# A change to a kernel

A Trainium2 kernel in Tile. Each change is traced through the code before it is run; then its result is given, and at the end why.

## The kernel

This version passes the check below. Parts that the changes do not touch are left out, as marked.

~~~python
import itertools
from contextlib import ExitStack
import concourse.bass as bass
import concourse.tile as tile
from concourse import mybir
from concourse.bass import ts
from concourse.masks import make_identity
from concourse._compat import with_exitstack
F32 = mybir.dt.float32
BF16 = mybir.dt.bfloat16
AF = mybir.ActivationFunctionType
ALU = mybir.AluOpType
AX = mybir.AxisListType
PSUM = bass.MemoryType.PSUM
P = 128
EPS = 1e-5
BIG = 3.0e38
EXP_LN = "natural_log_exp_and_others"
HALF = 1.5e38
@with_exitstack
def attn_moe_block(
    ctx: ExitStack,
# ... lines 23 to 42 left out
):
    nc = tc.nc
    B, T, D = x.shape
    NT = T // P
    QC = 256
    TQ = QC // P
    NQ = T // QC
    BC = 512
    NB = T // BC
    TB = BC // P
    NH = wq.shape[1] // P
    L = wk_up.shape[0]
    G = wk_down.shape[1] // L
    R = NH // G
    scale = float(P) ** -0.5
    E, _, MI = w_gate.shape
    A, _, AI = anchor_w_gate.shape
    SI = shared_w_gate.shape[1]
    NG, TOPG, TOPK = 4, 2, 6
    EG = E // NG
    EC = P // MI
    AC = P // AI
    EH, AH = EG // EC, A // NG // AC
    NC = EH + AH
    GW = EG + A // NG
    assert AH == 1 and EG * MI == EH * P and GW * NG == E + A
    SL = 256
    JL = SL // P
    parts = [(b, t, TB) for b in range(B) for t in range(0, NT, TB)]
    NTS = TB * len(parts)
    NS = TOPG * NTS * P // SL + NG - 1
    full_after = [-(-(TOPG * n * TB * P - NG * (SL - 1)) // SL) for n in (2, 3)]
    ROW = D + E + A + NG
    const = ctx.enter_context(tc.tile_pool(name="const", bufs=1))
    work = ctx.enter_context(tc.tile_pool(name="work", bufs=2))
    small = ctx.enter_context(tc.tile_pool(name="small", bufs=2))
    psum = ctx.enter_context(tc.tile_pool(name="psum", bufs=1, space=PSUM))
    def bank(name, dtype=F32):
        return psum.tile([P, 2048 // mybir.dt.size(dtype)], dtype, tag="s", name=name, bufs=7)
    def acc(name):
        return psum.tile([P, 512], F32, tag="o", name=name, bufs=1)
    x_sb = [const.tile([P, NT, D], F32, name=f"x{b}") for b in range(B)]
    xr = [x[b].rearrange("(t p) d -> p t d", p=P) for b in range(B)]
    wq_sb = work.tile([P, NH, P], F32, tag="wide", name="wq_sb", bufs=3)
    wkup_sb = const.tile([L, P], F32, name="wkup_sb")
    wvup_sb = const.tile([L, P], F32, name="wvup_sb")
    wkd_sb = const.tile([P, G, L], F32, name="wkd_sb")
    wvd_sb = const.tile([P, G * L], F32, name="wvd_sb")
    wo_sb = const.tile([P, NH, D], F32, name="wo_sb")
    gw_sb = const.tile([E, D], F32, name="gw_sb")
    bias_sb = const.tile([P, E], F32, name="bias_sb")
    half = NT // 2
    nc.sync.dma_start(out=x_sb[0][:, 0:half, :], in_=xr[0][:, 0:half, :])
    nc.scalar.dma_start(out=wkup_sb, in_=wk_up)
# ... lines 97 to 101 left out
    nc.sync.dma_start(out=wkd_sb, in_=wk_down.rearrange("d (g l) -> d g l", l=L))
    nc.sync.dma_start(out=x_sb[0][:, half:NT, :], in_=xr[0][:, half:NT, :])
    nc.sync.dma_start(out=wvd_sb, in_=wv_down)
    nc.sync.dma_start(out=wvup_sb, in_=wv_up)
# ... lines 106 to 109 left out
    dram = ctx.enter_context(tc.tile_pool(name="dram", bufs=1, space=bass.MemoryType.DRAM))
    wgu = dram.tile([NG, P, 2, NC * P], F32, name="wgu")
# ... lines 112 to 119 left out
                in_=aw[ts(g, AC), :, :].rearrange("a h i -> h a i"),
            )
    wd_sb = const.tile([P, NG * NC, D], F32, name="wd_sb")
    for g in range(NG):
        nc.sync.dma_start(
            out=wd_sb[:, g * NC : g * NC + EH, :],
            in_=w_down[ts(g, EG), :, :].rearrange("(c e) i h -> (e i) c h", e=EC),
        )
        nc.sync.dma_start(
            out=wd_sb[:, g * NC + EH, :], in_=anchor_w_down[ts(g, AC), :, :].rearrange("a i h -> (a i) h")
        )
    sgu_sb = const.tile([P, 2 * SI], F32, name="sgu_sb")
    nc.sync.dma_start(out=sgu_sb[:, 0:SI], in_=shared_w_gate)
    nc.sync.dma_start(out=sgu_sb[:, SI : 2 * SI], in_=shared_w_up)
    swd_sb = const.tile([2 * SI, D], F32, name="swd_sb")
    nc.sync.dma_start(out=swd_sb[SI : 2 * SI, :], in_=shared_w_down)
    placed = dram.tile([NS * SL, ROW], F32, name="placed")
    results = dram.tile([NTS * P * TOPG + NS * SL, D], F32, name="results")
    cw_slots = [dram.tile([E + A, SL], F32, name=f"cw_slot{i}") for i in range(NS)]
    nc.scalar.preload_act_table_set(EXP_LN)
    ones = const.tile([P, P], BF16, name="ones")
    nc.gpsimd.memset(ones, 1.0)
    ident = const.tile([P, P], F32, name="ident")
    make_identity(nc, ident)
    minus_half = const.tile([P, 1], F32, name="minus_half")
    nc.gpsimd.memset(minus_half, -0.5)
    ident_bf = const.tile([P, P], BF16, name="ident_bf")
    nc.gpsimd.tensor_copy(ident_bf, ident)
    later = const.tile([P, P], BF16, name="later")
    nc.gpsimd.memset(later, 0.0)
    nc.gpsimd.affine_select(
        out=later, in_=later, compare_op=ALU.is_ge, fill=-BIG, base=0,
        pattern=[[-1, P]], channel_multiplier=1,
    )
    NU = G * NQ
    neg_parts = []
    for i in range(3):
        t = const.tile([P, TQ, R, L], BF16, name=f"parts{i}")
        nc.gpsimd.memset(t, 0.0)
        neg_parts.append(t)
    rep = const.tile([P, L], F32, name="rep")
    nc.gpsimd.tensor_tensor(rep, ident[:, 0:L], ident[:, L : 2 * L], ALU.add)
    for k in range(2, P // L):
        nc.gpsimd.tensor_tensor(rep, rep, ident[:, k * L : (k + 1) * L], ALU.add)
    ones32 = const.tile([P, L], F32, name="ones32")
    nc.gpsimd.memset(ones32, 1.0)
    before = const.tile([P, P], BF16, name="before")
    nc.gpsimd.memset(before, 1.0)
    nc.gpsimd.affine_select(
        out=before, in_=before, compare_op=ALU.is_ge, fill=0.0, base=-1,
        pattern=[[1, P]], channel_multiplier=-1,
    )
    number = const.tile([1, NS], F32, name="number")
    for i in range(NS):
        nc.gpsimd.memset(number[:, i : i + 1], float(i))
    zero = const.tile([P, D + E + A], F32, name="zero")
    nc.gpsimd.memset(zero, 0.0)
    spare_i, spare = (
        work.tile([P, JL * ROW], dtype, tag="got", name=name, bufs=3)[:, 0 : NS * JL * NG].rearrange(
            "p (k g) -> p k g", g=NG
        )
        for dtype, name in ((mybir.dt.int32, "spare_i"), (F32, "spare"))
    )
    nc.gpsimd.iota(
        spare_i, [[P, NS * JL], [0, NG]], base=NTS * P * TOPG, channel_multiplier=1
    )
    nc.gpsimd.tensor_copy(spare, spare_i)
    step_by = const.tile([1, len(parts), NG], F32, name="step_by")
    nc.gpsimd.memset(step_by, 1.0)
    nc.gpsimd.memset(step_by[:, :, 0:1], float(1 - NG))
    nc.gpsimd.memset(step_by[:, 0:1, 0:1], 0.0)
    step_by = step_by.rearrange("p k g -> p (k g)")
    by_place = placed.rearrange("(k p) c -> p k c", p=P)
    nc.sync.dma_start(
        out=by_place[:, :, 0 : D + E + A],
        in_=zero.unsqueeze(1).to_broadcast([P, NS * JL, D + E + A]),
    )
    nc.sync.dma_start(out=by_place[:, :, D + E + A : ROW], in_=spare)
    token_i = const.tile([P, NTS], mybir.dt.int32, name="token_i")
    nc.gpsimd.iota(token_i, [[TOPG * P, NTS]], base=0, channel_multiplier=TOPG)
    token_row = const.tile([P, NTS], F32, name="token_row")
    nc.gpsimd.tensor_copy(token_row, token_i)
    E_ = mybir.EngineType
    ctx.enter_context(tc.manual_schedule(engines={E_.PE, E_.DVE, E_.Activation, E_.Pool, E_.SP}))
    loaded = [EXP_LN]
    def tables(name):
        if name != loaded[0]:
            nc.scalar.preload_act_table_set(name)
            loaded[0] = name
    side, ends, moves = [], [], []
    wakes, now = {}, 0
    HOP = 2
    def tick():
        nonlocal now
        now += 1
        for queue in (ends, moves, side):
            for piece in list(queue):
                if wakes.get(piece, 0) > now:
                    continue
                gap = next(piece, queue)
                if gap is queue:
                    queue.remove(piece)
                elif gap != 0:
                    wakes[piece] = now + (gap or 1)
                    break
    upT = const.tile([P, 2 * L + E], F32, name="upT")
    wkupT, wvupT, gwT = upT[:, 0:L], upT[:, L : 2 * L], upT[:, 2 * L : 2 * L + E]
    aq = const.tile([P, G, R * L], F32, name="aq")
    ao = const.tile([P, G, D], F32, name="ao")
    wkr = const.tile([P, G, R, L], F32, name="wkr")
    def fold_queries():
        pt = bank("pt_up")
        nc.tensor.transpose(pt[:, 0:L], wkup_sb, ident[0:L, 0:L])
        nc.vector.tensor_copy(wkupT, pt[:, 0:L])
        wqT = work.tile([P, NH, P], F32, tag="wide", name="wqT", bufs=3)
        for g in range(G):
            heads = range(g * R, (g + 1) * R)
            pt = bank("pt_wq")
            for i, h in enumerate(heads):
                nc.tensor.transpose(pt[:, ts(i, P)], wq_sb[:, h, :], ident)
            nc.scalar.copy(wqT[:, g * R : (g + 1) * R, :].rearrange("p h d -> p (h d)"), pt)
            yield
        for g in range(G):
            pa = bank("pa")
            for i in range(R):
                nc.tensor.matmul(
                    pa[:, ts(i, L)], lhsT=wqT[:, g * R + i, :], rhs=wkupT, start=True, stop=True
                )
            nc.scalar.mul(aq[:, g, :], pa[:, 0 : R * L], scale)
            yield
    def awake(n):
        idle = bank("idle")
        for _ in range(n):
            nc.tensor.matmul(
                idle, lhsT=ones, rhs=ones.unsqueeze(1).to_broadcast([P, 4, P]),
                start=True, stop=True,
            )
    def fold_values():
        pt = bank("pt_up2")
        nc.tensor.transpose(pt[:, 0:L], wvup_sb, ident[0:L, 0:L])
        nc.tensor.transpose(pt[:, L : L + E], gw_sb, ident[0:E, 0:E])
        nc.scalar.copy(upT[:, L : 2 * L + E], pt[:, 0 : L + E])
        yield
        pa = bank("pao")
        for g in range(G):
            for r in range(R):
                nc.tensor.matmul(
                    pa[ts(r, L), ts(g, D)], lhsT=wvupT, rhs=wo_sb[:, g * R + r, :],
                    start=True, stop=True,
                )
        nc.scalar.copy(ao.rearrange("p g c -> p (g c)"), pa[:, 0 : G * D])
        yield
    class Norm:
        def __init__(self, n, name):
            self.n = n
            for k, shape in (("st", [P, n, 6]), ("mv", [P, n, 2]), ("v", [P, n]), ("r0", [P, n]), ("t", [P, n]),
                             ("rs", [P, n]), ("nb", [P, n])):
                setattr(self, k, small.tile(shape, F32, tag=f"{k}{n}", name=f"{k}_{name}", bufs=3))
            self.var = self.mv[:, :, 1]
        def stats(self, srcs, first=0):
            for i, s in enumerate(srcs, first):
                nc.vector.bn_stats(self.st[:, i, :], s)
            for i in range(first, first + len(srcs)):
                nc.vector.bn_aggr(self.mv[:, i, :], self.st[:, i, :])
        def root(self):
            eng, v, t, r0 = nc.gpsimd, self.v, self.t, self.r0
            eng.tensor_scalar(v, self.var, EPS, None, ALU.add)
            eng.tensor_tensor(r0, v, minus_half.to_broadcast([P, self.n]), ALU.pow)
            eng.tensor_tensor(t, r0, r0, ALU.mult)
            eng.tensor_tensor(t, t, v, ALU.mult)
            eng.tensor_scalar(t, t, -0.5, 1.5, ALU.mult, ALU.add)
            eng.tensor_tensor(self.rs, r0, t, ALU.mult)
            eng.tensor_tensor(t, self.mv[:, :, 0], self.rs, ALU.mult)
            eng.tensor_scalar(self.nb, t, -1.0, None, ALU.mult)
        def apply(self, dst, src, i):
            nc.vector.tensor_scalar(
                dst, src, self.mv[:, i, 0:1], self.rs[:, i : i + 1], ALU.subtract, ALU.mult
            )
        def apply_act(self, dst, src, i):
            nc.scalar.activation(
                dst, src, AF.Identity, bias=self.nb[:, i : i + 1], scale=self.rs[:, i : i + 1]
            )
    def transposed(src, dst, name):
        pt = bank(f"pt_{name}")
        for i in range(4):
            nc.tensor.transpose(pt[:, ts(i, P)], src[:, i, :], ident)
        nc.scalar.copy(dst, pt)
    qkv = []
    for b in range(B):
        qT = work.tile([P, G, T], F32, tag="qT", name=f"qT{b}", bufs=2)
        kT = work.tile([P, G, T], F32, tag="kT", name=f"kT{b}", bufs=2)
        v = work.tile([P, NT, G * L], F32, tag="v", name=f"v{b}", bufs=2)
        qkv.append((qT, kT, v))
    projected = {}
    def project(b, c):
        qT, kT, v = qkv[b]
        xn = work.tile([P, TB, D], F32, tag="xn", name=f"xn{b}{c}", bufs=4)
        tiles = range(c * TB, (c + 1) * TB)
        norm = Norm(TB, f"in{b}{c}")
        norm.stats([x_sb[b][:, t, :] for t in tiles])
        yield b * HOP or 1
        norm.root()
        yield b * HOP or 1
        for i, t in enumerate(tiles):
            (norm.apply_act if b else norm.apply)(xn[:, i, :], x_sb[b][:, t, :], i)
        yield b * HOP or 1
        xnT = work.tile([P, BC], F32, tag="xnT", name=f"xnT{b}{c}")
        transposed(xn, xnT, f"xn{b}{c}")
        yield b * HOP or 1
        for g in range(G):
            for w, dst in (
                (wkr[:, g, :, :].rearrange("p r l -> p (r l)"), kT), (aq[:, g, :], qT),
            ):
                pp = bank(f"pp{b}")
                nc.tensor.matmul(pp, lhsT=w, rhs=xnT, start=True, stop=True)
                nc.scalar.copy(dst[:, g, ts(c, BC)], pp)
            projected[b, c] = g
            yield
        pv = bank(f"pvl{b}")
        for i in range(TB):
            nc.tensor.matmul(
                pv[:, ts(i, G * L)], lhsT=xnT[:, ts(i, P)], rhs=wvd_sb, start=True, stop=True
            )
        nc.scalar.copy(
            v[:, c * TB : (c + 1) * TB, :].rearrange("p t c -> p (t c)"), pv[:, 0 : TB * G * L]
        )
        projected[b, c] = G
        yield
# ... lines 348 to 353 left out
    def segments(q):
        tiles = [(j, (q * TQ + j + 1) * P) for j in range(TQ)]
        found = [[(j, 0, min(n, BC))] for j, n in tiles]
        found += [[(j, BC, n)] for j, n in tiles if n > BC]
        found.sort(key=lambda part: part[0][1] - part[0][2])
        while len(found) > q + 1:
            found[-2:] = [found[-2] + found[-1]]
        assert all(sum(k1 - k0 for _, k0, k1 in part) <= BC for part in found)
        return found
    def maxima(u):
        b, g, q = u
        qT, kT, _ = qkv[b]
        nm = small.tile([P, 2, TQ, R], F32, tag="nm", name=f"nm{b}{g}{q}", bufs=4)
        for i, part in enumerate(segments(q)):
            banks = [bank(f"sm{b}{g}{q}{i}") for _ in range(R)]
            at = 0
            ends = []
            for j, k0, k1 in part:
                qt = q * TQ + j
                for r in range(R):
                    nc.tensor.matmul(
                        banks[r][:, at : at + k1 - k0], lhsT=qT[ts(r, L), g, ts(qt, P)],
                        rhs=kT[ts(r, L), g, k0:k1], start=(at == 0), stop=False,
                        skip_group_check=True,
                    )
                at += k1 - k0
                if k1 == (qt + 1) * P:
                    ends.append(at)
            for r in range(R):
                for end in ends:
                    nc.tensor.matmul(
                        banks[r][:, end - P : end], lhsT=ident_bf, rhs=later, start=False,
                        stop=True, skip_group_check=True,
                    )
            for r in range(R):
                at = 0
                for j, k0, k1 in part:
                    nc.vector.tensor_reduce(
                        nm[:, k0 // BC, j, r : r + 1], banks[r][:, at : at + k1 - k0], AX.X,
                        ALU.max, negate=True,
                    )
                    at += k1 - k0
            if i == q:
                if (q + 1) * QC > BC:
                    nc.vector.tensor_tensor(nm[:, 0, :, :], nm[:, 0, :, :], nm[:, 1, :, :], ALU.min)
                split(u, nm[:, 0, :, :])
            yield
    def split(u, m0):
        parts = neg_parts[units.index(u) % len(neg_parts)]
        for k in range(3):
            part = parts[:, :, :, k]
            nc.gpsimd.tensor_copy(part, m0)
            if k < 2:
                nc.gpsimd.tensor_tensor(m0, m0, part, ALU.subtract)
    def turn(u):
        b, g, q = u
        parts = neg_parts[units.index(u) % len(neg_parts)]
        pt = bank(f"pm{b}{g}{q}", BF16)
        for i, j in enumerate((*range(TQ), TQ - 1)):
            nc.tensor.transpose(
                pt[:, ts(i, P)], parts[:, j, :, :].rearrange("p r l -> p (r l)"), ident_bf
            )
        mT = work.tile([P, QC + P], BF16, tag="mT", name=f"mT{b}{g}{q}", bufs=6)
        nc.vector.tensor_copy(mT, pt[:, 0 : QC + P])
        negT[u] = mT
    def pieces(u, s):
        if s < u[2]:
            return [(2 * s, 0, 0, QC), (2 * s + 1, QC, 0, QC)]
        return [(2 * s, 0, 0, QC), (2 * s + 1, QC, P, P)]
    def numerators(u, s):
        b, g, q = u
        qT, kT, _ = qkv[b]
        banks = [bank(f"s{b}{g}{q}{s}") for _ in range(R)]
        for i, (kt, at, lo, n) in enumerate(pieces(u, s)):
            for r in range(R):
                rows = ts(r, L)
                nc.tensor.matmul(
                    banks[r][:, at : at + n], lhsT=kT[rows, g, ts(kt, P)],
                    rhs=qT[rows, g, q * QC + lo : q * QC + lo + n], start=(i == 0), stop=False,
                    skip_group_check=True,
                )
        mT = negT[u]
        m = at + n
        for r in range(R):
            rows = ts(r, L)
            if s < q:
                less = mT[rows, 0:QC].unsqueeze(1).to_broadcast([L, 2, QC])
                dst = banks[r].rearrange("p (i c) -> p i c", c=QC)
            else:
                less, dst = mT[rows, :], banks[r][:, 0:m]
            nc.tensor.matmul(
                dst, lhsT=ones[rows, :], rhs=less, start=False, stop=True, skip_group_check=True
            )
        tables(EXP_LN)
        pr = work.tile([P, R, 2 * QC], F32, tag="wide", name=f"pr{b}{g}{q}{s}", bufs=3)
        for r in range(R):
            nc.scalar.activation(pr[:, r, 0:m], banks[r][:, 0:m], AF.Exp)
        if s == q:
            own = pr.rearrange("p r (i c) -> p r i c", c=QC)[:, :, :, 0:P]
            nc.gpsimd.affine_select(
                out=own, in_=own, compare_op=ALU.is_ge, fill=0.0, base=0,
                pattern=[[0, R], [0, 2], [1, P]], channel_multiplier=-1,
            )
        return pr
    ot = {}
    def values(u, s, pr, o):
        b, g, _ = u
        for kt, at, lo, n in pieces(u, s):
            for r in range(R):
                nc.tensor.matmul(
                    o[ts(r, L), lo : lo + n], lhsT=qkv[b][2][:, kt, ts(g, L)],
                    rhs=pr[:, r, at : at + n],
                    start=(kt == 0), stop=False, skip_group_check=True,
                )
    def sums(u, s, pr, o):
        for kt, at, lo, n in pieces(u, s):
            for r in range(R):
                nc.tensor.matmul(
                    o[ts(r, L), QC + lo : QC + lo + n], lhsT=ones32,
                    rhs=pr[:, r, at : at + n], start=False, stop=True, skip_group_check=True,
                )
        b, g, q = u
        if s == q:
            t = work.tile([P, 2 * QC], F32, tag="raw", name=f"raw{b}{g}{q}", bufs=3)
            nc.scalar.copy(t, o)
            ends.append(normalized(u, t))
    def normalized(u, t):
        b, g, q = u
        own, total = t[:, 0:QC], t[:, QC : 2 * QC]
        r = work.tile([P, QC], F32, tag="rsum", name=f"rsum{b}{g}{q}", bufs=2)
        tables(EXP_LN)
        nc.scalar.activation(r, total, AF.Ln)
        nc.scalar.activation(r, r, AF.Exp, scale=-1.0)
        yield HOP
        ot[u] = work.tile([P, QC], F32, tag="ot", name=f"ot{b}{g}{q}", bufs=NU + 2)
        nc.gpsimd.tensor_tensor(total, total, r, ALU.mult)
        nc.gpsimd.tensor_scalar(total, total, -1.0, 2.0, ALU.mult, ALU.add)
        nc.gpsimd.tensor_tensor(own, own, r, ALU.mult)
        nc.gpsimd.tensor_tensor(ot[u], total, own, ALU.mult)
        yield
    def attention():
        items = [(u, gen) for u in units for gen in [maxima(u)] for _ in range(u[2] + 1)]
        through = {u: i + 1 for i, (u, _) in enumerate(items)}
        need = [through[units[0]]]
        for k in range(1, len(steps)):
            ahead = steps[min(k if k < 4 else k + 1, len(steps) - 1)][0]
            need.append(max(need[-1], through[ahead]))
        done = 0
        turned = 0
        finished = 0
        def one_item():
            nonlocal done, finished
            u, gen = items[done]
            while projected.get((u[0], u[2] * QC // BC), -1) < u[1]:
                tick()
            assert units.index(u) < turned + len(neg_parts)
            next(gen)
            done += 1
            finished += through[u] == done
        def turn_ready(upto):
            nonlocal turned
            while turned < upto:
                turn(units[turned])
                turned += 1
        o = {}
        waiting = None
        def weigh(entry):
            u, s, pr = entry
            while projected.get((u[0], u[2] * QC // BC), -1) < G:
                tick()
            if s == 0:
                o[u] = acc(f"o{u[0]}{u[1]}{u[2]}")
            values(u, s, pr, o[u])
        for k, (u, s) in enumerate(steps):
            while done < need[k]:
                one_item()
                if k == 0:
                    tick()
                    awake(3)
            ready = finished
            turn_ready(units.index(u) + 1)
            pr = numerators(u, s)
            if k > 5:
                tick()
            if waiting:
                weigh(waiting)
            turn_ready(ready)
            tick()
            if done < len(items):
                one_item()
            if k > 5:
                tick()
            if waiting:
                sums(*waiting, o[waiting[0]])
            waiting = (u, s, pr)
            tick()
            if any(need[j] - done > j - k - 1 for j in range(k + 1, len(steps))):
                one_item()
                tick()
        weigh(waiting)
        sums(*waiting, o[waiting[0]])
    chosen = const.tile([P, NTS, NG], F32, name="chosen")
    preceded = const.tile([P, NTS, NG], F32, name="preceded")
    routed = set()
    hTs = {}
    rows = {}
    for b in range(B):
        hTs[b] = const.tile([P, T], F32, name=f"hT{b}")
    def route(s):
        b, t0, n = parts[s]
        name = f"{b}{t0}"
        while any((b, g, q) not in ot for g in range(G) for q in range(t0 // TQ, (t0 + n) // TQ)):
            yield 0
        yield HOP
        x1 = x_sb[b][:, t0 : t0 + n, :]
        tiles = range(n)
        norm = Norm(n, f"attn{name}")
        an = work.tile([P, n, D], F32, tag="xn", name=f"an{name}", bufs=4)
        po = bank(f"po{name}")
        for t in tiles:
            for g in range(G):
                nc.tensor.matmul(
                    po[:, ts(t, P)],
                    lhsT=ot[b, g, (t0 + t) // TQ][:, ts((t0 + t) % TQ, P)], rhs=ao[:, g, :],
                    start=(g == 0), stop=(g == G - 1),
                )
        yield
        nc.scalar.copy(an.rearrange("p t d -> p (t d)"), po)
        yield HOP
        norm.stats([an[:, t, :] for t in tiles])
        yield HOP
        norm.root()
        yield HOP
        for t in tiles:
            norm.apply_act(an[:, t, :], an[:, t, :], t)
        for t in (0, 2):
            part = x1[:, t : t + 2, :]
            nc.gpsimd.tensor_tensor(part, part, an[:, t : t + 2, :], ALU.add)
        yield HOP + 1
        norm = Norm(n, f"moe{name}")
        norm.stats([x1[:, t, :] for t in tiles])
        yield HOP
        norm.root()
        yield HOP
        row = rows[s] = const.tile([P, n, ROW], F32, name=f"rows{name}")
        h, cw = row[:, :, 0:D], row[:, :, D : D + E + A]
        for t in tiles:
            norm.apply_act(h[:, t, :], x1[:, t, :], t)
        yield HOP
        hT = hTs[b][:, t0 * P : (t0 + n) * P]
        pt = bank(f"pt_h{name}")
        for t in tiles:
            nc.tensor.transpose(pt[:, ts(t, P)], h[:, t, :], ident)
        yield
        nc.scalar.copy(hT, pt)
        yield HOP
        pl = bank(f"pl{name}")
        for t in tiles:
            nc.tensor.matmul(pl[:, ts(t, E)], lhsT=hT[:, ts(t, P)], rhs=gwT, start=True, stop=True)
        yield
        def scratch(kind, shape):
            return small.tile([P, n, *shape], F32, tag=kind, name=f"{kind}{name}", bufs=2)
        score = scratch("score", [E])
        flat = score.rearrange("p t e -> p (t e)")
        in_attention = loaded[0] == EXP_LN
        if in_attention:
            nc.scalar.activation(flat, pl[:, 0 : n * E], AF.Exp, scale=-1.0)
        else:
            loaded[0] = None
            nc.scalar.activation(flat, pl[:, 0 : n * E], AF.Sigmoid)
        yield HOP
# ... lines 625 to 651 left out
        gm = scratch("gm", [NG])
        own = chosen[:, s * TB : s * TB + n, :]
        nc.vector.tensor_tensor(own, grep[:, :, 0:NG], gs[:, :, 0:NG], ALU.not_equal)
        nc.vector.tensor_scalar(gm, own, -0.5, 2.0 * HALF, ALU.add, ALU.mult)
        nc.vector.tensor_tensor(
            ms[:, :, 0:E].rearrange("p t (g e) -> p t g e", e=EG),
# ... lines 658 to 702 left out
        yield
        own = chosen[:, s * TB : s * TB + n, :]
        below = preceded[:, s * TB : s * TB + n, :]
        nc.gpsimd.memset(below[:, :, 0:1], 0.0)
        for g in range(1, NG):
            nc.gpsimd.tensor_tensor(
                below[:, :, g : g + 1], below[:, :, g - 1 : g], own[:, :, g - 1 : g], ALU.add
            )
        nc.gpsimd.tensor_tensor(
            row[:, :, D + E + A : ROW], below,
            token_row[:, s * TB : s * TB + n].unsqueeze(2).to_broadcast([P, n, NG]), ALU.add,
        )
        routed.add(("weights", s))
        yield
    place_of = const.tile([P, TOPG, NTS], mybir.dt.uint32, name="place_of")
    starts = const.tile([P, len(parts), NG], F32, name="starts")
    base = const.tile([P, NG], F32, name="base")
    taken = const.tile([P, NG], F32, name="taken")
    nslots = const.tile([P, 1], F32, name="nslots")
    between = small.tile([P, 1], F32, tag="between", name="between", bufs=1)
    NK = 24
    key = const.tile([1, NK], F32, name="key")
# ... lines 725 to 728 left out
    def tiny(name, shape, dtype=F32):
        return small.tile(shape, dtype, tag=name, name=name, bufs=1)
    def place(s):
        while ("weights", s) not in routed or s and ("places", s - 1) not in routed:
            yield 0
        own = chosen[:, s * TB : (s + 1) * TB, :]
        mb = tiny("mb", [P, TB, NG], BF16)
        nc.gpsimd.tensor_copy(mb, own)
        yield HOP
        pp = bank(f"rank{s}")
# ... lines 739 to 751 left out
        yield HOP
        rank, total = rank[:, 0:TB, :], rank[:, TB, :]
        eng = nc.gpsimd
        free, rest, more, new, near, far, up = (
            tiny(k, [P, NG]) for k in ("free", "rest", "more", "new", "near", "far", "up")
        )
        eng.tensor_scalar(free, taken, -1.0, float(SL), ALU.mult, ALU.add)
        eng.tensor_tensor(rest, total, free, ALU.subtract)
        eng.tensor_scalar(more, rest, 0.0, None, ALU.is_gt)
        eng.tensor_scalar(new, rest, float(SL), None, ALU.is_gt)
# ... lines 762 to 776 left out
        eng.tensor_tensor(pos, pos, rank, ALU.add)
        eng.tensor_tensor(pos, pos, own, ALU.mult)
        pos2 = tiny("pos2", [P, TB, NG])
        eng.tensor_tensor(pos2, pos, preceded[:, s * TB : (s + 1) * TB, :], ALU.mult)
        eng.tensor_tensor(pos, pos, pos2, ALU.subtract)
        for k, p in enumerate((pos, pos2)):
            eng.tensor_tensor(p[:, :, 0:2], p[:, :, 0:2], p[:, :, 2:4], ALU.add)
            eng.tensor_tensor(p[:, :, 0], p[:, :, 0], p[:, :, 1], ALU.add)
            eng.tensor_copy(place_of[:, k, s * TB : (s + 1) * TB], p[:, :, 0])
        moves.append(move_rows(s))
        eng.tensor_tensor(up, start, new, ALU.add)
        eng.tensor_copy(nslots, up[:, NG - 1 : NG])
# ... lines 789 to 791 left out
        eng.tensor_tensor(base, base, up, ALU.add)
        eng.tensor_tensor(taken, taken, total, ALU.add)
        eng.tensor_scalar(new, new, float(SL), None, ALU.mult)
        eng.tensor_tensor(taken, taken, new, ALU.subtract)
        routed.add(("places", s))
        yield HOP
        if s:
            yield from ordered(s)
    def move_rows(s):
        yield HOP
        for k in range(TOPG):
            for t in range(TB):
# ... lines 804 to 813 left out
                yield 2
        routed.add(("moved", s))
    order = const.tile([1, NK], F32, name="order")
    def ordered(s):
        flag, slot = tiny("flag", [1, NK]), tiny("slot", [1, NG])
# ... lines 819 to 864 left out
        groups = const.tile([1, NS], mybir.dt.int32, name=f"groups{s}")
        nc.vector.tensor_copy(groups, group)
        if s < 3:
            slots = const.tile([1, NS], mybir.dt.int32, name=f"slots{s}")
            nc.vector.tensor_copy(slots, order[:, 0:NS])
        yield HOP
        def load(t, lo, hi, most, engines):
            _, found = nc.values_load_multi_w_load_instructions(
                t[0:1, lo:hi], engines=engines, min_val=0, max_val=most,
                skip_runtime_bounds_check_because="the tables hold slots and groups alone",
            )
            return dict(zip(range(lo, hi), found))
        some.groups.update(load(groups, *known, NG - 1, (E_.PE, E_.SP, E_.Pool)))
        if s < 3:
            some.slots.update(load(slots, known[0], known[1] if s == 1 else NS, NS - 1, (E_.SP,)))
        routed.add(("order", s))
    def weights(name, src):
        wb = work.tile([P, 2, NC * P], F32, tag="wb", name=f"wb{name}")
        nc.sync.dma_start(out=wb, in_=src)
        return wb
    def spread_tile(name):
        return work.tile([P, NC * SL], F32, tag="spread", name=f"spread{name}", bufs=3)
    def quarter(name):
        return work.tile([P, QC], F32, tag="quarter", name=name, bufs=6)
    class Slots:
        groups, slots = {}, {}
        wbs, got, hTp, spreads, acc_of, to_row = {}, {}, {}, {}, {}, {}
        done = 0
        def begin(self):
            while ("order", 1) not in routed or ("moved", 1) not in routed:
                yield 0
            self.fetch_weights(0)
# ... lines 897 to 904 left out
            self.fetch_spread(1)
            routed.add("begun")
        def ready(self, i, what):
            if i >= full_after[0]:
                while (what, 2 if i < full_after[1] else 3) not in routed:
                    tick()
        def fetch_weights(self, i):
            if i < NS:
                self.ready(i, "order")
                self.wbs[i] = weights(
                    f"s{i}", wgu[bass.ds(self.groups[i], 1)].rearrange("o h k c -> h (o k) c")
                )
        def fetch_rows(self, i):
            if i < NS:
                self.ready(i, "moved")
                t = work.tile([P, JL * ROW], F32, tag="got", name=f"got{i}", bufs=3)
                self.got[i] = t.rearrange("p (j c) -> p j c", j=JL)
                nc.sync.dma_start(
                    out=self.got[i].unsqueeze(1),
                    in_=placed.rearrange("(s p j) c -> p s j c", p=P, j=JL)[
                        :, bass.ds(self.slots[i], 1), :, :
                    ],
                )
        def turn_rows(self, i):
# ... lines 929 to 943 left out
            self.to_row[i] = small.tile([P, JL], mybir.dt.uint32, tag="to_row", name=f"to_row{i}", bufs=4)
            nc.gpsimd.tensor_copy(
                self.to_row[i].unsqueeze(2), got[:, :, D + E + A : ROW][:, :, bass.ds(self.groups[i], 1)]
            )
        def fetch_spread(self, i):
            if i >= NS:
                return
            t = self.spreads[i] = spread_tile(f"s{i}").rearrange("p (c t) -> p c t", t=SL)
            own = cw_slots[i][bass.ds(self.groups[i] * GW, GW), :]
            for e in range(EC):
                nc.sync.dma_start(
                    out=t[ts(e, MI), 0:EH, :].rearrange("p c t -> p (c t)"),
                    in_=own[ts(e, EH), :].rearrange("c t -> (c t)").partition_broadcast(MI),
                )
            for a in range(AC):
                nc.sync.dma_start(
                    out=t[ts(a, AI), EH, :], in_=own[EG + a, :].partition_broadcast(AI)
                )
        def hidden(self, i, k):
            wb, hT, sp = self.wbs[i], self.hTp[i], self.spreads[i]
            hid = work.tile([P, 2 * SL], F32, tag="hid", name=f"hids{i}{k}", bufs=5)
            pair = range(2 * k, min(2 * k + 2, NC))
            if len(pair) == 2:
                pg, pu = (bank(f"p{n}s{i}{k}") for n in "gu")
                both = [(pg, 0, 0), (pu, 0, 1)]
            else:
                pg = pu = bank(f"pa{i}")
                both = [(pg, 0, 0), (pg, SL, 1)]
            for p, at, m in both:
                for c in pair:
                    lo = at + (c - pair[0]) * SL
                    nc.tensor.matmul(
                        p[:, lo : lo + SL], lhsT=wb[:, m, ts(c, P)], rhs=hT,
                        start=(lo == 0), stop=(c == pair[-1]), skip_group_check=True,
                    )
            n = len(pair) * SL
            up = pu[:, both[1][1] : both[1][1] + n]
            loaded[0] = None
            nc.scalar.activation(hid[:, 0:n], pg[:, 0:n], AF.Silu)
            nc.vector.tensor_tensor(hid[:, 0:n], hid[:, 0:n], up, ALU.mult)
            nc.vector.tensor_tensor(
                hid[:, 0:n], hid[:, 0:n],
                sp[:, pair[0] : pair[-1] + 1, :].rearrange("p c t -> p (c t)"), ALU.mult,
            )
            return hid
        def down(self, i, k, hid):
            if k == 0:
                self.acc_of[i] = acc(f"ys{i}")
            o = self.acc_of[i]
            for c in range(2 * k, min(2 * k + 2, NC)):
                w = wd_sb[:, bass.ds(self.groups[i] * NC + c, 1), :].rearrange("p o d -> p (o d)")
                for j in range(JL):
                    at = (c - 2 * k) * SL + j * P
                    nc.tensor.matmul(
                        o[:, ts(j, D)], lhsT=hid[:, at : at + P], rhs=w,
                        start=(c == 0 and j == 0), stop=(c == NC - 1), skip_group_check=True,
                    )
            if 2 * k + 2 >= NC:
                y = quarter(f"ys{i}")
                nc.scalar.copy(y, o[:, 0 : JL * D])
                for j in range(JL):
                    nc.gpsimd.memset(between, 0.0)
                    move = nc.gpsimd.indirect_dma_start(
                        out=results[:, :],
                        out_offset=bass.IndirectOffsetOnAxis(ap=self.to_row[i][:, j : j + 1], axis=0),
                        in_=y[:, ts(j, D)], in_offset=None,
                    )
                    tc.declare_no_dep(move.ins, group="results", reason="each row is one place's")
                    tc.add_to_no_dep_group("results", move.ins)
                self.done = i + 1
        def run(self):
            while "begun" not in routed:
                tick()
            ahead = []
            for i in range(NS):
                for k in range(-(-NC // 2)):
                    ahead.append((i, k, self.hidden(i, k)))
                    if len(ahead) > 2:
                        self.down(*ahead.pop(0))
                    if k == 0:
                        self.turn_rows(i + 2)
                        self.fetch_weights(i + 1)
                    if k == 2:
                        self.fetch_spread(i + 2)
                        self.fetch_rows(i + 3)
                    for _ in range(3):
                        tick()
            for entry in ahead:
                self.down(*entry)
    def finish(s):
        b, t0, n = parts[s]
        while ("weights", s) not in routed:
            yield 0
        yield 3
        ps = bank(f"psh{s}")
        nc.tensor.matmul(
            ps, lhsT=sgu_sb, rhs=hTs[b][:, t0 * P : (t0 + n) * P], start=True, stop=True
        )
        yield
        sh = work.tile([P, BC], F32, tag="sh", name=f"sh{s}", bufs=1)
        loaded[0] = None
        nc.scalar.activation(sh[SI : 2 * SI, :], ps[0:SI, :], AF.Silu)
        yield HOP
        nc.vector.tensor_tensor(sh[SI : 2 * SI, :], sh[SI : 2 * SI, :], ps[SI : 2 * SI, :], ALU.mult)
        yield HOP
        py = bank(f"py{s}")
        for t in range(n):
            nc.tensor.matmul(
                py[:, ts(t, D)], lhsT=sh[SI : 2 * SI, ts(t, P)], rhs=swd_sb[SI : 2 * SI, :],
                start=True, stop=True,
            )
        yield
        own = shares[s] = work.tile([P, n, D], F32, tag="xn", name=f"shared{s}", bufs=4)
        nc.scalar.copy(own.rearrange("p t d -> p (t d)"), py)
        yield
        while some.done < (min(NS, TOPG * 3 * TB * P // SL + NG - 1) if s < 3 else NS):
            yield 0
        last = s == len(parts) - 1
        yield 0 if last else 8
        both = work.tile([P, R, 2 * QC], F32, tag="wide", name=f"y{s}", bufs=3)
        both = both.rearrange("p r c -> p (r c)")[:, 0 : n * TOPG * D]
        nc.sync.dma_start(
            out=both.rearrange("p (t c) -> p t c", t=n),
            in_=results[0 : NTS * P * TOPG, :].rearrange("(t p k) d -> p t (k d)", p=P, k=TOPG)[
                :, s * TB : s * TB + n, :
            ],
        )
        yield 4
        both = both.rearrange("p (t k d) -> p t k d", t=n, k=TOPG)
        y = both[:, :, 0, :]
        eng = nc.vector if last else nc.gpsimd
        eng.tensor_tensor(y, y, both[:, :, 1, :], ALU.add)
        eng.tensor_tensor(own, y, own, ALU.add)
        yield HOP
        norm = Norm(n, f"out{s}")
        norm.stats([own[:, t, :] for t in range(n)])
        yield HOP
        norm.root()
        yield HOP
        for t in range(n):
            norm.apply_act(own[:, t, :], own[:, t, :], t)
        yield HOP
        eng.tensor_tensor(own, own, x_sb[b][:, t0 : t0 + n, :], ALU.add)
        nc.sync.dma_start(
            out=out[b, t0 * P : (t0 + n) * P, :].rearrange("(t p) d -> p t d", p=P), in_=own
        )
        yield
    shares = {}
    first, second = project(0, 0), project(0, 1)
    fold = fold_queries()
    nc.gpsimd.tensor_copy(wkr, wkd_sb.unsqueeze(2).to_broadcast([P, G, R, L]))
    awake(7)
    for piece in (
        first, first, fold, None, fold, first, second, None, second, fold, first, fold, second,
        first, second,
    ):
        if piece is None:
            awake(3)
        else:
            next(piece)
    side += [first, second, fold_values(), project(1, 0), project(1, 1)]
    some = Slots()
    for s in range(len(parts)):
        side += [route(s), place(s)]
        if s == 1:
            side.append(some.begin())
    attention()
    side += [finish(s) for s in range(len(parts))]
    some.run()
    while side or ends or moves:
        tick()
_INS = [
    "L0_attn_x", "L0_attn_wq", "L0_attn_wk_down", "L0_attn_wv_down", "L0_attn_wk_up",
    "L0_attn_wv_up", "L0_attn_wo", "L0_ffn_gate_weight", "L0_ffn_gate_bias", "L0_ffn_w_gate",
    "L0_ffn_w_up", "L0_ffn_w_down", "L0_ffn_shared_w_gate", "L0_ffn_shared_w_up",
    "L0_ffn_shared_w_down", "L0_ffn_anchor_w_gate", "L0_ffn_anchor_w_up", "L0_ffn_anchor_w_down",
]
_OUTS = [((2, 1024, 128), "float32")]
def kernel(**inputs):
    import numpy as _np
    import concourse.bacc as _bacc
    import concourse.tile as _tile
    from concourse import mybir as _mybir
    from concourse.bass_utils import run_bass_kernel_spmd as _run
    nc = _bacc.Bacc("TRN2", target_bir_lowering=False, num_devices=1)
    arrays, args = {}, []
    for name in _INS:
        a = _np.ascontiguousarray(inputs[name])
        arrays[f"in_{name}_dram"] = a
        args.append(nc.dram_tensor(f"in_{name}_dram", a.shape, _mybir.dt.from_np(a.dtype), kind="ExternalInput").ap())
    for i, (shape, dtype) in enumerate(_OUTS):
        dt = _mybir.dt.from_np(_np.dtype(dtype))
        args.append(nc.dram_tensor(f"out_{i}_dram", shape, dt, kind="ExternalOutput").ap())
    with _tile.TileContext(nc) as tc:
        attn_moe_block(tc, *args)
    r = _run(nc, [arrays], core_ids=[0])
    got = tuple(r.results[0][f"out_{i}_dram"] for i in range(len(_OUTS)))
    return got[0]
~~~

## The check

Each version is built for the chip and then run in the instruction-level simulator with its race detector on. The run must end, and the outputs must be finite and agree with the reference within bounds. A version can fail by a data race, a semaphore race, a deadlock, NaN or inf, wrong values, a read of memory that it has not written, or a refusal by the build. The simulator fills memory that was never written with NaN and refuses most reads of bytes that still belong to an earlier tile. Tile gives a tile its slot at its first write; tiles of one tag take their slots in the order in which the code first writes them, while other ready work may be reordered; a deadlock over slots is found when the kernel is built.

## Change 1, to the kernel above

~~~diff
--- before.py
+++ after.py
@@ -208,11 +208,12 @@
             loaded[0] = name
     side, ends, moves = [], [], []
     wakes, now = {}, 0
+    at_once = [1]
     HOP = 2
     def tick():
         nonlocal now
         now += 1
-        for queue in (ends, moves, side):
+        for queue, most in ((ends, 1), (moves, 1), (side, at_once[0])):
             for piece in list(queue):
                 if wakes.get(piece, 0) > now:
                     continue
@@ -221,7 +222,9 @@
                     queue.remove(piece)
                 elif gap != 0:
                     wakes[piece] = now + (gap or 1)
-                    break
+                    most -= 1
+                    if not most:
+                        break
     upT = const.tile([P, 2 * L + E], F32, name="upT")
     wkupT, wvupT, gwT = upT[:, 0:L], upT[:, L : 2 * L], upT[:, 2 * L : 2 * L + E]
     aq = const.tile([P, G, R * L], F32, name="aq")
@@ -486,10 +489,9 @@
         nc.scalar.activation(r, r, AF.Exp, scale=-1.0)
         yield HOP
         ot[u] = work.tile([P, QC], F32, tag="ot", name=f"ot{b}{g}{q}", bufs=NU + 2)
-        nc.gpsimd.tensor_tensor(total, total, r, ALU.mult)
-        nc.gpsimd.tensor_scalar(total, total, -1.0, 2.0, ALU.mult, ALU.add)
-        nc.gpsimd.tensor_tensor(own, own, r, ALU.mult)
-        nc.gpsimd.tensor_tensor(ot[u], total, own, ALU.mult)
+        nc.vector.scalar_tensor_tensor(total, total, -1.0, r, ALU.mult, ALU.mult)
+        nc.vector.tensor_tensor(own, own, r, ALU.mult)
+        nc.vector.scalar_tensor_tensor(ot[u], total, 2.0, own, ALU.add, ALU.mult)
         yield
     def attention():
         items = [(u, gen) for u in units for gen in [maxima(u)] for _ in range(u[2] + 1)]
@@ -530,6 +532,8 @@
                 if k == 0:
                     tick()
                     awake(3)
+            if k == NT:
+                at_once[0] = 2
             ready = finished
             turn_ready(units.index(u) + 1)
             pr = numerators(u, s)
@@ -1032,7 +1036,7 @@
                 self.down(*entry)
     def finish(s):
         b, t0, n = parts[s]
-        while ("weights", s) not in routed:
+        while ("weights", s) not in routed or s and ("shared", s - 1) not in routed:
             yield 0
         yield 3
         ps = bank(f"psh{s}")
@@ -1052,8 +1056,9 @@
                 py[:, ts(t, D)], lhsT=sh[SI : 2 * SI, ts(t, P)], rhs=swd_sb[SI : 2 * SI, :],
                 start=True, stop=True,
             )
-        yield
-        own = shares[s] = work.tile([P, n, D], F32, tag="xn", name=f"shared{s}", bufs=4)
+        routed.add(("shared", s))
+        yield
+        own = work.tile([P, n, D], F32, tag="xn", name=f"shared{s}", bufs=4)
         nc.scalar.copy(own.rearrange("p t d -> p (t d)"), py)
         yield
         while some.done < (min(NS, TOPG * 3 * TB * P // SL + NG - 1) if s < 3 else NS):
@@ -1088,7 +1093,6 @@
             out=out[b, t0 * P : (t0 + n) * P, :].rearrange("(t p) d -> p t d", p=P), in_=own
         )
         yield
-    shares = {}
     first, second = project(0, 0), project(0, 1)
     fold = fold_queries()
     nc.gpsimd.tensor_copy(wkr, wkd_sb.unsqueeze(2).to_broadcast([P, G, R, L]))
~~~

### Trace

1. The diff, hunk by hunk.
 - `at_once = [1]` and the new `tick`: up to `at_once[0]` pieces of `side` advance per tick, while `ends` and `moves` still take one. This changes the order in which code is emitted.
 - `normalized`: four Pool operations become three DVE operations on `total`, `own`, `r` and `ot[u]`, with tags "raw", "rsum" and "ot".
 - `attention`: at `k == NT`, which is 8, `at_once[0] = 2`, and it stays so.
 - `finish`: the start also waits for `("shared", s - 1)`.
 - `finish`: `routed.add(("shared", s))` after the `py` matmuls, and `own` is no longer stored in `shares`.
 - `shares = {}` is removed.

2. The new `tick` by hand. With `most` = 1, a piece that yields None or a positive gap takes `most` to 0 and the loop breaks, as before. A piece that yields 0 costs nothing, and an exhausted one is removed without a break, both as before. With `most` = 2 the second awake piece also runs. The loop walks `list(queue)`, so removal is safe. `place` appends to `moves`, not to the list being walked. The old behaviour is exact until step 8.

3. Can `tick` be re-entered from inside a piece, which would be an error on a running generator? `ready` calls `tick()` only for `i >= full_after[0]`. With T = 1024, B = 2, four parts and TB = 4, `full_after[0]` = ceil((2·2·4·128 − 4·255)/256) = ceil(1028/256) = 5. `begin` prints `fetch_weights(0)` and `fetch_spread(1)`; the lines between them are left out. `run` is not a generator in any queue. The printed lines give no re-entry.

4. The arithmetic in `normalized`. Formerly total ← total·r, then 2 − total, own ← own·r, ot ← total·own. Now total ← (total·−1)·r, own ← own·r, ot ← (total + 2)·own. The two agree; negation is exact, so rounding is alike in fp32.

5. Operands of those DVE operations. All are F32 SBUF tiles [P, 256] starting at partition 0. The Trainium skill's VectorE page warns of two SBUF inputs starting in different quadrants; here both start in quadrant 0. No PSUM operand appears, since `nc.scalar.copy(t, o)` already moved the accumulator to SBUF. Writing over `total` as in0 walks the same elements in place, unshifted. That page also warns that DRAIN does not make a same-engine read-after-write safe; the tiles are tracked and Tile places the waits, none of these operations being in a declared no-dependency group.

6. Does moving them to DVE make a cycle? The engine lists are in program order. The first DVE operation waits for the ACT `Exp` on `r`, emitted at least HOP = 2 ticks earlier. That `Exp` waits on `raw`, copied from `o`, whose matmuls precede it. None of these waits on later DVE work. The write of `ot[u]` may need a slot: NU + 2 = 10 with NU = G·NQ. G = 2 and L = 32 fit the [P, 2L+E] and 512-column layouts, so NU = 8. The eleventh `ot` needs the first released by a route's `po` matmul. The unit order is left out; but `ot` lifetimes only shrink when `side` runs faster, and `po` needs only `ot`, `ao` and a bank. No cycle follows from the printed lines.

7. Two side pieces at once: is the PSUM tag "s", with 7 banks, oversubscribed? `numerators` and `maxima` take R = 4 banks each and emit their `Exp` or reduces before any tick. `turn` takes one bank and copies it at once. In `project`, `pp`, `pv` and `pt_xn` are copied in the same piece step. Only `po`, `pt_h` and `pl` in `route`, and possibly the rank bank in `place` (partly left out), are held over a bare `yield`. That wakes the piece at now + 1. If two pieces take banks at tick t, both are awake at t + 1 and release then unless earlier pieces in the list go first; two per tick makes that less likely. Two held, three with a delay, plus 4 is at most 7. This is tight but within the pool.

8. Norm tags have 3 buffers. Live from `stats` to `apply` early in `attention()`, candidates are project(1,0), project(1,1) and route(0): three. route(0)'s "moe" Norm is first written after the "attn" Norm's `apply_act` is emitted. A fourth would need route(1) at the same stage. route(1) needs `ot` for q = 2 and 3 of both groups, many steps later, and by then the projections, first in the list, have passed their short Norm stage. The route scratch tags have 2 buffers, so three routes in their middle would be too many; routes become ready with attention, parts of a batch being units apart, and each advances faster now than before.

9. The single-buffer tags of `place`. `while ... s and ("places", s - 1) not in routed` keeps the bodies apart. After that flag `ordered(s)` overlaps `place(s + 1)`; both can move in one tick. Could `nslots` be overwritten before `ordered(s)` reads it? The reads are left out. `place(s + 1)` stands later in the list and must pass several HOP yields before its `tensor_copy(nslots, ...)`, while `ordered(s)` starts two ticks after the flag. With HOP = 2 the old one-per-tick rule also let two pieces alternate at equal pace, so the printed order gives no inversion.

10. `finish`, tag "sh", bufs=1. At two per tick, finish(0) and finish(1) would write `sh0` and `sh1` in one tick while the `py` matmuls of the first came later. The new flag closes this: finish(1) leaves its loop only after the `py` matmuls of finish(0) are emitted, then yields 3 before `ps` and its own Silu. Each flag depends on `("weights", s)`, which every route sets, so the chain 0→1→2→3 ends.

11. Tag "xn", bufs=4: finish(0) to finish(2) hold three `shared` tiles until output, and route(3)'s `an` can be the fourth. finish(3) needs `("weights", 3)`, set after route(3)'s last read of `an`, so its tile gets that slot. Tag "wide", bufs=3: finish(0..2) start `both` once `done` is 15 of NS = 19, and finish(3) only at 19, about 36 ticks later, when the adds that read the first three have been emitted.

12. `shares`: the only printed uses are the removed store and definition; later lines use the local `own`, assigned in the same generator. `fold_values` stands before every route in `side`, so `ao` and `gwT` are written before a route reads them.

13. Weighing. No certain fault was found. The riskiest new access is the second `sh` write in `finish`, closed by `s and ("shared", s - 1) not in routed`. Residual risk is a deadlock over banks or small tags with two pieces per tick, where parts of `place`, `ordered` and the unit order are left out. The forecast is that the version passes.

Verdict before the run: it passes the check (chance of passing: 77 in 100).

### Result

The version passed the check. It also gave the right result on a Trainium2 chip.

## Why change 1 passed

A near version deadlocked:

~~~text
DeadlockException: Deadlock detected!
Tile sh1_4036 (needed by I-4037, InstActivation from kernel.py::1049) is waiting for a slot of tag 'sh' of pool 'work' (bufs=1); all of that tag's slots are held by sh0_4033.
If the tiles on a line above must be live at the same time, raise bufs= for their tag or give some of them another tag.
  line 1141, in kernel: with _tile.TileContext(nc) as tc:
~~~

From that version to this one:

~~~diff
--- before.py
+++ after.py
@@ -1037,5 +1037,5 @@
     def finish(s):
         b, t0, n = parts[s]
-        while ("weights", s) not in routed:
+        while ("weights", s) not in routed or s and ("shared", s - 1) not in routed:
             yield 0
         yield 3
@@ -1057,6 +1057,7 @@
                 start=True, stop=True,
             )
-        yield
-        own = shares[s] = work.tile([P, n, D], F32, tag="xn", name=f"shared{s}", bufs=4)
+        routed.add(("shared", s))
+        yield
+        own = work.tile([P, n, D], F32, tag="xn", name=f"shared{s}", bufs=4)
         nc.scalar.copy(own.rearrange("p t d -> p (t d)"), py)
         yield
@@ -1093,5 +1094,4 @@
         )
         yield
-    shares = {}
     first, second = project(0, 0), project(0, 1)
     fold = fold_queries()
~~~

The easiest place to break is `sh` in `finish`, allocated with `tag="sh"` and `bufs=1`. Each `finish(s)` writes its tile with a Silu and last reads it in the `py` matmuls, after two `yield HOP`. With `at_once[0] = 2`, two `finish` pieces that start together can emit both Silu writes before either emits its `py` matmuls.

The near version's message fits that: `sh1_4036`, needed by an `InstActivation`, waits for the only slot, held by `sh0_4033`. The later reads that would release `sh0` likely stand behind that activation in code order; the message names only the tiles.

Among the lines that differ, the protection is `s and ("shared", s - 1) not in routed`, paired with `routed.add(("shared", s))` after the `py` loop. So `finish(1)` takes `ps`, and then `sh`, only after the last reads of `sh0` are emitted. The removed `shares` storage is unrelated, since only a local `own` is used. The rule of one slot for this tag, with first writes in code order, comes from the check's description and the message; it decides here because `tc.manual_schedule` keeps each engine's list in program order. The kernel before the change had no such flag; its one-piece tick spaced the pieces in some order that the printed lines do not fully fix.

The trace in hindsight. Step 10 decided it and named the near version's very collision.

Step 7 is false in "Only `po`, `pt_h` and `pl` in `route`, and possibly the rank bank": `finish` holds `ps` over a `yield` and a `yield HOP`, and `py` over a `yield`. These come after `attention()`, so the four banks of `numerators` do not compete with them.

Step 6 rests G = 2 on layouts that also admit G = 4, but the value is right: the start-up list advances `fold` four times and `fold_queries` yields 2G times, so G = 2, NU = 8 and the eleventh `ot` hold. A guess: step 11's 36 ticks need three pairs per slot, and the value of NC is not printed. Steps 7 and 9 lean on left-out lines. The pass settles slot deadlock at build; the chip run gave the right result there.

To carry over. When a change lets several cooperative pieces advance per tick, check each single-buffer tag that those pieces share, and find the line that keeps the next first write behind the previous tile's last read in code order.
